# A change to a kernel

A Trainium2 kernel in Tile. Each change is traced through the code before it is run; then its result is given, and at the end why.

## The inputs

The reference program's inputs, by name, type and shape:

~~~text
L0_attn_x: float32 [2, 1024, 128]
L0_attn_Wg_w: float32 [128, 128]
L0_attn_Wg_b: float32 [128]
L0_attn_Wr_w: float32 [128, 128]
L0_attn_Wr_b: float32 [128]
L0_attn_Wk_w: float32 [128, 128]
L0_attn_Wk_b: float32 [128]
L0_attn_Wv_w: float32 [128, 128]
L0_attn_Wv_b: float32 [128]
L0_attn_Wo_w: float32 [128, 128]
L0_attn_Wo_b: float32 [128]
L0_attn_mg: float32 [128]
L0_attn_mr: float32 [128]
L0_attn_mk: float32 [128]
L0_attn_mv: float32 [128]
L0_attn_w: float32 [16, 8]
L0_attn_u: float32 [16, 8]
L0_ffn_Wqkv: float32 [6, 128, 3072]
L0_ffn_q_scale: float32 [6, 64]
L0_ffn_k_scale: float32 [6, 64]
L0_ffn_Wo: float32 [6, 1024, 128]
L0_ffn_ln_g: float32 [6, 128]
L0_ffn_ln_b: float32 [6, 128]
L0_ffn_W1: float32 [6, 128, 682]
L0_ffn_b1: float32 [6, 682]
L0_ffn_W2: float32 [6, 341, 128]
L0_ffn_b2: float32 [6, 128]
L0_c: float32 [2, 128]
L0_wmod: float32 [128, 768]
L1_attn_w_qkv: float32 [3072, 128]
L1_attn_w_out: float32 [128, 1024]
L1_attn_rel_bias: float32 [255, 16]
L1_ffn_gate_w: float32 [128, 8]
L1_ffn_w1: float32 [8, 128, 512]
L1_ffn_b1: float32 [8, 512]
L1_ffn_w2: float32 [8, 512, 128]
L1_ffn_b2: float32 [8, 128]
L1_c: float32 [2, 128]
L1_wmod: float32 [128, 768]
~~~

## The kernel

This version passes the check below. Parts that the changes do not touch are left out, as marked.

~~~python
from contextlib import ExitStack
import numpy as np
import concourse.bass as bass
import concourse.tile as tile
from concourse import mybir
F32 = mybir.dt.float32
AF = mybir.ActivationFunctionType
ALU = mybir.AluOpType
AX = mybir.AxisListType
PSUM = bass.MemoryType.PSUM
B, N, D = 2, 1024, 128
T = B * N
SEG = 512
NSEG = T // SEG
PER_B = N // SEG
TT = SEG // 128
# ... lines 17 to 19 left out
NP = H // 2
# ... lines 21 to 28 left out
G0, GD = 16, 8
E = 8
F1 = 512
NREL = 255
NKT = N // 128
# ... lines 34 to 40 stand in the diff
C_B2 = C_LNB + DEPTH
C_B1 = C_B2 + DEPTH
C_C0 = C_B1 + DEPTH * 6
C_C1 = C_C0 + B
C_EB1 = C_C1 + B
# ... lines 46 to 49 left out
NTT = N // 128
NCONST = K_TAB + 4 * NTT * DH
class WindowStep:
    def __init__(self, layer, seg, first):
        self.layer, self.seg, self.first, self.start = layer, seg, first, seg % PER_B == 0
# ... lines 55 to 59 left out
        self.step, self.t, self.before = step, t, before
class Net:
# ... lines 62 to 75 left out
    def psum(self, es, name, singles, doubles):
        self.ps1 = None
        if singles:
            self.ps1 = es.enter_context(
                self.tc.tile_pool(name=f"{name}_ps1", bufs=singles, space=PSUM)
            )
        if doubles:
            self.ps2 = es.enter_context(
                self.tc.tile_pool(name=f"{name}_ps2", bufs=doubles, space=PSUM)
# ... lines 85 to 96 left out
    def get(self, pool, shape, tag, bufs=None):
        self.n += 1
        return pool.tile(shape, F32, tag=tag, name=f"{tag}{self.n}", bufs=bufs)
    def col(self, i, rows=128):
        return self.cols[:rows, i : i + 1]
    def transposed(self, parts):
        ps = self.bank()
        for i, part in enumerate(parts):
# ... lines 105 to 107 left out
    def turn_table_loads(self):
        home = self.ctx.enter_context(
            self.tc.tile_pool(name="rel_turned", bufs=1, space=bass.MemoryType.DRAM)
        )
        self.rel = home.tile([H, 512], F32, tag="rel", name="rel_turned")
# ... lines 113 to 119 left out
        return self.get(pool, [128, H, DH], tag, bufs=bufs).rearrange("p h d -> p (h d)")
# ... lines 121 to 124 left out
    def modulation(self, which, wm, s):
        nc = self.nc
        ps = self.bank()
        for j in range(6):
            nc.tensor.matmul(
                ps[:, j * B : (j + 1) * B], wm[:, j * D : (j + 1) * D], s, start=True, stop=True
            )
        mod = self.const.tile([128, 6, B], F32, tag=f"mod{which}", name=f"mod{which}")
        nc.vector.tensor_copy(mod.rearrange("p j b -> p (j b)"), ps[:, : 6 * B])
# ... lines 134 to 136 left out
    def clamped_gates(self, mod):
        nc = self.nc
        for j in (2, 5):
            g = mod[:, j]
            size = self.small([128, B], "gsize")
# ... lines 142 to 144 left out
            sign = self.small([128, B], "gsign")
            nc.vector.tensor_scalar(sign, g, 0.0, 2.0, ALU.is_ge, ALU.mult)
            nc.vector.scalar_tensor_tensor(g, sign, -1.0, size, ALU.add, ALU.mult)
    def recurrence_loads(self):
# ... lines 149 to 166 left out
        self.load_attention(self.steps[0])
        return wm, self.load_modulation(1)
    def silu(self):
        nc = self.nc
        c = self.cols[:, C_C0 : C_C0 + 2 * B]
        s = self.small([128, 2 * B], "silu")
# ... lines 173 to 175 left out
    def recurrence_weights(self):
# ... lines 177 to 188 left out
        for w, m in ((self.w_now, mix), (self.w_old, rest)):
            nc.gpsimd.tensor_tensor(
                w, self.w_sq[:, :4], m.unsqueeze(2).to_broadcast([128, 4, D]), ALU.mult
# ... lines 192 to 197 left out
    def centred_by_two(self, out, blocks, mv, rstd, less):
        for i in range(TT):
            src = blocks[:, i * 128 : (i + 1) * 128]
            if i % 2 == 0:
                self.nc.vector.tensor_scalar(
                    out[:, i], src, mv[:, i, 0:1], rstd[:, i : i + 1], ALU.subtract, ALU.mult
                )
            else:
                self.nc.scalar.activation(
                    out[:, i], src, AF.Identity, bias=less[:, i : i + 1], scale=rstd[:, i : i + 1]
# ... lines 208 to 216 left out
    def rec_h(self, s, xn):
        b, i = s // PER_B, s % PER_B
        ps = self.transposed([xn[:, k] for k in range(TT)])
# ... lines 220 to 226 left out
    def rec_mixed(self, ps, j, s):
        b, i = s // PER_B, s % PER_B
# ... lines 229 to 232 left out
        else:
            mm(ps[:, 1:], old, h[:, : SEG - 1], start=False, stop=False)
            mm(ps[:, 0:1], old, h[:, N - 1 :], start=False, stop=True)
    def banks(self, n):
        if self.ps1 is not None:
            return [self.bank() for _ in range(n)]
        ps = self.two()
        return [ps[:, i] for i in range(n)]
    def rec_keys(self, s):
        ps = self.banks(2)
# ... lines 243 to 246 left out
        (ps,) = self.banks(1)
# ... lines 248 to 251 left out
        self.nc.scalar.activation(kv, ps, AF.Identity, bias=self.col(C_BK))
    def rec_values(self, s, ps=None):
# ... lines 254 to 257 left out
    def rec_scanned(self, s):
        nc = self.nc
        b, i = s // PER_B, s % PER_B
        ps = kv = self.rec_ps.pop(s)
# ... lines 262 to 265 left out
        if i < PER_B - 1:
# ... lines 267 to 270 left out
        (ps,) = self.banks(1)
# ... lines 272 to 276 left out
        (ps,) = self.banks(1)
        self.rec_mixed(ps, 0, s)
        g = self.gate[s] = self.get(self.work, [128, SEG], tag, bufs=bufs)
        self.nc.scalar.activation(g, ps, AF.Sigmoid, bias=self.col(C_BG))
    def mean_matrices(self):
        nc = self.nc
        heads = self.ident.rearrange("p (g c) -> p g c", c=GD)
        own = self.small([128, G0], "own_head")
        nc.vector.tensor_reduce(own, heads, AX.X, ALU.add)
        nc.vector.tensor_scalar(
            self.head_mean.rearrange("p (g c) -> p g c", c=GD),
            own.unsqueeze(2).to_broadcast([128, G0, GD]),
# ... lines 289 to 292 left out
        nc.vector.tensor_tensor(self.less_head, self.ident, self.head_mean, ALU.subtract)
# ... lines 294 to 298 left out
        (ps,) = self.banks(1)
        nc.tensor.matmul(ps, self.less_head, self.rw[s], start=True, stop=True)
# ... lines 301 to 304 left out
        (ps,) = self.banks(1)
        nc.tensor.matmul(ps, mean, self.kv[s], start=True, stop=True)
        nc.scalar.activation(ps, ps, AF.Ln, bias=self.eps)
        nc.scalar.activation(ps, ps, AF.Exp, scale=-0.5)
# ... lines 309 to 313 left out
    def rec_residual(self, s):
        nc = self.nc
        b = s // PER_B
        (ps,) = self.banks(1)
# ... lines 318 to 321 left out
        nc.scalar.activation(x, ps, AF.Identity, bias=self.out_bias[:, b : b + 1])
    def rec_out(self, s):
        nc = self.nc
        b = s // PER_B
        (ps,) = self.banks(1)
# ... lines 327 to 329 left out
    def first_centred(self, s):
        nc = self.nc
        b = s // PER_B
        (ps,) = self.banks(1)
        nc.tensor.matmul(ps, self.less_all, self.x1[s], start=True, stop=True)
        nc.scalar.activation(self.kv[s], ps, AF.Square)
        nc.scalar.mul(self.rw[s], ps, self.mod0[:, 4, b : b + 1])
    def first_deviation(self, s):
        self.deviation_of(s, self.all_mean.to_broadcast([128, 128]))
    def first_scaled(self, s, st=None):
        nc = self.nc
        b = s // PER_B
# ... lines 342 to 352 left out
    def opening(self, es, tiles):
        nc = self.nc
        first, own, other, late = 0, 1, PER_B, PER_B + 1
        zero, one, two = tiles[:3]
# ... lines 357 to 366 left out
        self.h = [px[:, b * N : (b + 1) * N] for b in range(B)]
        self.rec_moments(first)
        self.rec_moments(own)
        self.rec_deviations(first)
        normed = self.rec_centred(first)
        self.mod0 = self.modulation(0, wm0, silu[:, :B])
        self.rec_deviations(own)
        self.rec_h(first, normed)
        normed = self.rec_centred(own)
        self.rec_h(own, normed)
        self.rec_moments(other)
        self.rec_deviations(other)
        normed_other = self.rec_centred(other)
        self.rec_moments(late)
        self.mean_matrices()
        self.rec_keys(first)
        self.rec_deviations(late)
        normed_late = self.rec_centred(late)
# ... lines 385 to 388 left out
        self.prepare_pads(self.steps[0])
# ... lines 390 to 413 left out
        self.steps[0].weights = self.loaded[0]
# ... lines 415 to 489 left out
    def plan_windows(self, es, depth=DEPTH):
        self.wp = es.enter_context(self.tc.tile_pool(name="win_w", bufs=1, side="left"))
        self.right = ExitStack()
        self.wp_right = self.right.enter_context(
            self.tc.tile_pool(name="win_w_right", bufs=1, side="right")
        )
        self.order = [b * PER_B + i for i in range(PER_B) for b in range(B)]
        self.rot = [None, None]
        self.steps = [
            WindowStep(layer, s, k == 0) for layer in range(depth) for k, s in enumerate(self.order)
        ]
# ... lines 501 to 507 left out
    def first_block(self):
        tc = self.tc
        with ExitStack() as es:
            self.work = es.enter_context(tc.tile_pool(name="win", bufs=2, side="left"))
            self.work_right = self.right.enter_context(
                tc.tile_pool(name="win_right", bufs=2, side="right")
            )
            self.x1, self.x2, self.inputs = {}, {}, {}
            tiles, at = [], {}
# ... lines 517 to 522 left out
            engines = {
# ... lines 524 to 535 left out
    def window_end(self, tiles):
        second, last = tiles[-2:]
# ... lines 538 to 541 left out
        for st in self.steps[-4:-2]:
# ... lines 543 to 596 left out
    def window_pipeline(self, tiles):
# ... lines 598 to 600 left out
        for n in range(len(tiles)):
            now, next_, after, third = (tile_at(n + i) for i in range(4))
            last, second, before = (tile_at(n - i) for i in range(1, 4))
# ... lines 604 to 701 left out
        ps = self.two()
# ... lines 703 to 718 left out
        st.weights, wv, self.wo = self.loaded
        ps = self.two()
# ... lines 721 to 760 left out
        st.y = self.inputs[st.layer, st.seg]
# ... lines 762 to 764 left out
        nc, work = self.nc, self.work_right
        before = None if st.start else self.step_of[st.layer, st.seg - 1]
# ... lines 767 to 774 left out
    def rotary(self, st, a):
        nc = self.nc
        if st.seg < PER_B:
            rot = self.rot[a] = self.get(self.work_right, [128, 2, TT, DH], f"rot{a}")
            t0 = (st.seg % PER_B) * TT
            half = DH // 2
            sc = self.scales[:, a, st.layer]
            for kind in range(2):
# ... lines 783 to 785 left out
                for lo, width, other in ((0, DH, 0),) if kind == 0 else ((0, half, half), (half, half, 0)):
                    nc.gpsimd.tensor_tensor(
                        rot[:, kind, :, lo : lo + width],
                        tab[:, :, lo : lo + width],
                        sc[:, other : other + width].unsqueeze(1).to_broadcast([128, TT, width]),
                        ALU.mult,
                    )
        st.rot[a] = self.rot[a]
    def projected(self, x, a, ps=None):
        self.n += 1
        if a == 0:
            x.qk, x.sq = [None, None], [None, None]
# ... lines 798 to 813 left out
    def rotated(self, x, a, ps):
# ... lines 815 to 818 left out
        dst = x.qk[a] = self.get(self.work_right, [128, H, DH], f"qk{a}", bufs=3)
        nc.vector.tensor_tensor(
            dst,
            ps.rearrange("p a (h d) -> p (a h) d", d=DH),
            cos.unsqueeze(1).to_broadcast([128, H, DH]),
# ... lines 824 to 826 left out
        nc.vector.tensor_tensor(
            x.turned,
            halves[:, :, ::-1],
            sin.rearrange("p (e d) -> p e d", e=2).unsqueeze(1).to_broadcast([128, H, 2, half]),
            ALU.mult,
        )
    def summed(self, x, a):
        self.nc.vector.tensor_reduce(x.ss[:, a], x.sq[a], AX.X, ALU.add)
    def added(self, x, a):
        self.nc.gpsimd.tensor_tensor(
            x.qk[a], x.qk[a], x.turned.rearrange("p h e d -> p h (e d)"), ALU.add
# ... lines 838 to 843 left out
    def scaled(self, x, a, engine):
        engine.tensor_tensor(
            x.qk[a], x.qk[a], x.inv[:, a].unsqueeze(2).to_broadcast([128, H, DH]), ALU.mult
# ... lines 847 to 854 left out
    def heads(self, x):
        nc = self.nc
        x.qT = self.get(self.work_right, [128, NP, 128], "qT", bufs=1)
        for a, dst in ((0, x.qT), (1, x.kT[:, :, WIN:])):
            ps = self.two()
            flat = x.qk[a].rearrange("p h d -> p (h d)")
# ... lines 861 to 872 left out
        ps = x.scores = self.two()
# ... lines 874 to 885 left out
    def biased(self, x):
        nc = self.nc
        m = K_MASK + (KEYS if x.step.start and x.t == 0 else 0)
        mask = self.fixed[:, m : m + KEYS].unsqueeze(1).to_broadcast([128, H, KEYS])
# ... lines 890 to 895 left out
    def less_maximum(self, x):
        self.nc.gpsimd.tensor_tensor(
            x.p, x.p, x.max.unsqueeze(2).to_broadcast([128, H, KEYS]), ALU.subtract
# ... lines 899 to 901 left out
    def normalized(self, x):
# ... lines 903 to 906 left out
        nc.gpsimd.tensor_tensor(
            x.p, x.p, den.unsqueeze(2).to_broadcast([128, H, KEYS]), ALU.mult
# ... lines 909 to 911 left out
        ps = self.two()
# ... lines 913 to 924 left out
    def mixed_tokens(self, x):
        nc = self.nc
        x.px = self.get(self.work, [128, 4, H, BLK], "px", bufs=1)
        pairs = x.mixed = [self.two() for _ in range(2)]
        for old in range(2):
            for blk in range(4):
                r = slice(blk * BLK, (blk + 1) * BLK)
                nc.tensor.matmul(
                    pairs[blk // 2][:, blk % 2].rearrange("p (h q) -> p h q", q=BLK),
# ... lines 934 to 972 left out
        ps = self.two()
# ... lines 974 to 977 left out
        st.xn = self.get(self.work, [128, TT, 128], "wn_xn", bufs=1)
# ... lines 979 to 981 left out
        st.rstd = self.rstd(st.moments)
        st.less = self.small([128, TT], "wn_less")
# ... lines 984 to 997 left out
        st.w1, st.w2 = self.glu_weights
        st.hn = self.get(self.work, [128, SEG], "xf", bufs=2)
        self.scaled_features(st.xn, st.hn, self.col(C_LNG + st.layer), self.col(C_LNB + st.layer))
        st.u = []
    def glu_hidden(self, st, j):
# ... lines 1003 to 1005 left out
        ps = self.two()
# ... lines 1007 to 1014 left out
        st.u.append(u)
    def glu_outputs(self, st):
        nc = self.nc
        ps = self.two()
        for j, (f0, fn) in enumerate(FF_CHUNKS):
# ... lines 1020 to 1025 left out
    def second_block_opened(self):
        nc, io, tc = self.nc, self.io, self.tc
        def pool(name, bufs):
            return self.right.enter_context(tc.tile_pool(name=name, bufs=bufs, side="right"))
        self.right = self.ctx.enter_context(ExitStack())
        self.mw, self.moe = pool("moe_w", 1), pool("moe", 2)
        self.pieces, self.routed, self.ew = [], {}, {}
        self.right = self.ctx.enter_context(ExitStack())
        self.aw, self.att = pool("att_w", 1), pool("att", 2)
# ... lines 1035 to 1038 left out
        self.ah = [self.get(self.att, [128, N], "ah") for _ in range(B)]
        self.aqk, self.av = {}, {}
        self.load_routing()
    def first_norms(self, i):
        self.norm_pieces(self.x2[i], self.ah[0][:, i * SEG : (i + 1) * SEG], 1, 0, 0)
# ... lines 1044 to 1047 left out
    def second_block(self):
        tc = self.tc
        ET = mybir.EngineType
        engines = {ET.PE, ET.DVE, ET.Activation}
        with ExitStack() as es:
            self.disp = es.enter_context(tc.tile_pool(name="dispatch", bufs=1, side="left"))
            self.homes = es.enter_context(
                tc.tile_pool(name="dispatch_dram", bufs=1, space=bass.MemoryType.DRAM)
            )
            self.dispatch_tables()
            self.choice, self.plan, self.share, self.gathered, self.early = {}, {}, {}, {}, {}
            self.heads_out = es.enter_context(tc.tile_pool(name="att_out", bufs=1, side="left"))
            with ExitStack() as at:
# ... lines 1061 to 1067 stand in the diff
            self.rows = es.enter_context(tc.tile_pool(name="moe_rows", bufs=2, side="left"))
            rest = es.enter_context(tc.tile_pool(name="moe_rest", bufs=2, side="left"))
            self.psh = es.enter_context(tc.tile_pool(name="moe_psh", bufs=3, space=PSUM))
            self.onehot = lambda: self.get(rest, [128, N], "onehot", bufs=2)
            with tc.manual_schedule(engines=engines | {ET.SP}):
                self.experts(rest)
    def next_piece(self):
        if self.pieces:
            self.pieces.pop(0)()
    def attention(self, work):
        nc = self.nc
        tiles = [(b, c, t) for b in range(B) for c in range(NP) for t in range(NKT)]
        probs, turned = {}, {}
        qk, v = self.aqk, self.av
        oT = {}
        for n in range(len(tiles) + 3):
# ... lines 1084 to 1086 left out
            if n < len(tiles):
                b, c, t = tiles[n]
                scores = self.attention_scores(qk[b, c], t)
                if t >= NKT - 2:
                    self.attention_biased(qk[b, c], scores, t)
                negs = self.attention_maxima(scores)
            if before:
                second = self.attention_transposes(work, before[1], nc.vector.tensor_copy)
                turned[n - 2] = first, second
            if n < len(tiles):
                probs[n] = self.attention_probs(work, scores, negs)
            if last:
                lb, lc, lt = tiles[n - 3]
                if lc == 0 and lt == 0:
                    oT[lb] = self.get(self.heads_out, [128, NP, N], "aoT", bufs=1)
                self.attention_outputs(v[lb, lc], oT[lb], lc, lt, last)
            self.next_piece()
            if n >= len(tiles):
                self.next_piece()
            if last and lc == NP - 1 and lt % TT == TT - 1:
# ... lines 1107 to 1112 stand in the diff
                    qk[coming] = self.attention_qk(*coming)
                else:
                    v[coming] = self.attention_v(*coming)
            if n < len(tiles) and (b, c, t) == (0, NP - 3, 0):
                for i in range(PER_B):
                    self.norm_pieces(self.x2[PER_B + i], self.ah[1][:, i * SEG : (i + 1) * SEG], 1, 0, 1)
    def attention_qk(self, b, c):
        nc, h = self.nc, self.ah[b]
        out = []
        for a, tag in ((0, "aq"), (1, "ak")):
            ps = self.two_banks()
            for i in range(PER_B):
# ... lines 1125 to 1131 left out
            t = self.get(self.att, [128, N], tag)
# ... lines 1133 to 1137 left out
            out.append(t)
        return *out, [self.relative_bias(2 * c + par) for par in range(2)]
    def attention_v(self, b, c):
        nc, h = self.nc, self.ah[b]
        ps = self.two_banks()
# ... lines 1143 to 1150 left out
        v = self.get(self.att, [128, NKT, 128], "av")
        nc.scalar.copy(v.rearrange("p (a t) d -> p a (t d)", a=2), ps)
        return v
    def relative_bias(self, head):
        nc = self.nc
        t = self.get(self.att, [128, 3 * 128], "abias", bufs=4)
# ... lines 1157 to 1165 stand in the diff
        tok = slice(t * 128, (t + 1) * 128)
        scores = [self.two_banks() for _ in range(2)]
        for j in range(2):
            for par in range(2):
# ... lines 1170 to 1174 left out
    def attention_biased(self, qk, scores, t):
        f0, width = (128, 256) if t == NKT - 1 else (128, 128)
        for ps, bias in zip(scores, qk[2]):
            first = ps[:, 0, 0:width]
            self.nc.vector.tensor_tensor(first, first, bias[:, f0 : f0 + width][:, ::-1], ALU.add)
    def attention_maxima(self, scores):
        negs = []
        for ps in scores:
            neg = self.small([128, 1], "a_neg")
            self.nc.vector.tensor_reduce(neg, ps, AX.XY, ALU.max, negate=True)
            negs.append(neg)
        return negs
    def attention_probs(self, work, scores, negs):
        nc = self.nc
        probs = []
        for ps, neg in zip(scores, negs):
            p = self.get(work, [128, N], "ap", bufs=6)
# ... lines 1192 to 1197 left out
            probs.append(p)
# ... lines 1199 to 1201 left out
        ps = self.two_banks()
# ... lines 1203 to 1218 left out
    def attention_projected(self, seg, oT):
        nc = self.nc
        b, i = seg // PER_B, seg % PER_B
        ps = self.bank()
# ... lines 1223 to 1226 left out
        self.x3 = self.get(self.stream, [128, SEG], "x", bufs=NSEG + 1)
        nc.vector.scalar_tensor_tensor(self.x3, ps, self.mod1[:, 2, b : b + 1], self.x2[seg], ALU.mult, ALU.add)
    def norm_pieces(self, src, out, scale, bias, b, keep=None, home=None):
        nc, mod, st = self.nc, self.mod1, {}
        def tokens():
            ps = self.transposed([src[:, i * 128 : (i + 1) * 128] for i in range(TT)])
            xn = st["xn"] = keep if keep is not None else self.get(self.moe, [128, TT, 128], "ln_xn", bufs=2)
            nc.scalar.copy(xn.rearrange("p i d -> p (i d)"), ps)
        def moments():
            mv = st["mv"] = self.small([128, TT, 2], "ln_mv")
            for i in range(TT):
                one = self.small([128, 6], "ln_st")
                nc.vector.bn_stats(one, st["xn"][:, i])
                nc.vector.bn_aggr(mv[:, i], one)
        def centred():
            rstd = self.small([128, TT], "ln_rstd")
            nc.scalar.activation(rstd, st["mv"][:, :, 1], AF.Ln, bias=self.eps)
            nc.scalar.activation(rstd, rstd, AF.Exp, scale=-0.5)
            less = self.small([128, TT], "ln_less")
            nc.gpsimd.tensor_tensor(less, st["mv"][:, :, 0], rstd, ALU.mult)
            nc.gpsimd.tensor_scalar(less, less, -1.0, 1.0, ALU.mult, ALU.mult)
            xc = st["xc"] = self.get(self.moe, [128, TT, 128], "ln_xc", bufs=2)
            for i in range(TT):
                nc.scalar.activation(
                    xc[:, i],
                    st["xn"][:, i],
                    AF.Identity,
                    bias=less[:, i : i + 1],
# ... lines 1255 to 1261 stand in the diff
                out, ps, AF.Identity, bias=mod[:, bias, b : b + 1], scale=mod[:, scale, b : b + 1]
            )
        self.pieces += [tokens, moments, centred, scaled]
    def load_routing(self):
# ... lines 1266 to 1270 left out
    def spread_gates(self):
        nc = self.nc
        self.gates = self.get(self.mw, [128, B, D], "gates")
        for b in range(B):
            ps = self.bank()
            nc.tensor.matmul(
                ps[:, :D],
                self.mod1[:, 5, b : b + 1].to_broadcast([128, 128]),
# ... lines 1279 to 1283 left out
    def dispatch_tables(self):
        nc, io = self.nc, self.io
        self.count = self.get(self.disp, [128, 128], "count")
# ... lines 1287 to 1289 left out
        self.firsts = self.get(self.disp, [128, ROWS + 1], "firsts")
        nc.gpsimd.iota(
            self.firsts, [[128, ROWS + 1]], base=0, channel_multiplier=0, allow_small_or_imprecise_dtypes=True
        )
        self.pair = self.get(self.disp, [128, 2 * NKT], "pair")
        nc.gpsimd.iota(
            self.pair, [[128, 2 * NKT]], base=1, channel_multiplier=1, allow_small_or_imprecise_dtypes=True
        )
        self.spare = self.get(self.disp, [128, ROWS], "spare")
        nc.gpsimd.iota(
            self.spare,
            [[128, ROWS]],
            base=2 * N + 1,
# ... lines 1303 to 1305 left out
        self.ones = self.get(self.disp, [128, 128], "ones")
        nc.gpsimd.memset(self.ones, 1.0)
        self.earlier = self.get(self.disp, [128, 128], "earlier")
        nc.vector.tensor_scalar(self.earlier, self.count, self.pair[:, 0:1], 0.0, ALU.subtract, ALU.is_ge)
        def home(name, shape):
            return self.homes.tile(shape, F32, tag=name, name=name)
        self.table = home("expert_rows", [E, 128, EW])
# ... lines 1313 to 1315 left out
                out=self.table[e, :, F1 : 2 * F1].rearrange("p (c d) -> p c d", d=D),
                in_=io["ew2"][e].rearrange("(c p) d -> p c d", p=128),
            )
        nc.sync.dma_start(
# ... lines 1320 to 1351 stand in the diff
        def moments():
            nc.vector.tensor_copy(tokens.rearrange("p i d -> p (i d)"), st["ps"])
            mv = st["mv"] = self.small([128, TT, 2], "ln_mv")
            for i in range(TT):
                one = self.small([128, 6], "ln_st")
                nc.vector.bn_stats(one, tokens[:, i])
                nc.vector.bn_aggr(mv[:, i], one)
        def deviations():
            rstd = st["rstd"] = self.small([128, TT], "ln_rstd")
            nc.scalar.activation(rstd, st["mv"][:, :, 1], AF.Ln, bias=self.eps)
            nc.scalar.activation(rstd, rstd, AF.Exp, scale=-0.5)
        def centred():
            rstd, less = st["rstd"], self.small([128, TT], "ln_less")
            nc.vector.scalar_tensor_tensor(less, st["mv"][:, :, 0], -1.0, rstd, ALU.mult, ALU.mult)
            xc = st["xc"] = self.get(self.moe, [128, TT, 128], "ln_xc", bufs=2)
            for i in range(TT):
# ... lines 1368 to 1374 stand in the diff
        return dict(turned=turned, moments=moments, deviations=deviations, centred=centred, scaled=scaled)
    def dispatch(self, b):
        nc, st = self.nc, {}
        sel, cw = self.choice[b]
        pool = self.disp
        def get(shape, name, dtype=F32):
            self.n += 1
            return pool.tile(shape, dtype, tag=name, name=f"{name}{self.n}", bufs=1)
        def summed():
# ... lines 1384 to 1387 left out
        def counted():
            ps = st["ps"] = self.bank()
            flat = [x.rearrange("p t e -> p (t e)") for x in (sel, st["upto"])]
            nc.tensor.matmul(ps[:, : NKT * E], self.earlier, flat[0], start=True, stop=False)
# ... lines 1392 to 1396 left out
        def placed():
            ps = st["ps"]
            over = get([128, E, NKT], "over")
            nc.vector.tensor_tensor(
                over,
                ps[:, NKT * E : NKT * E + E].unsqueeze(2).to_broadcast([128, E, NKT]),
                self.firsts[:, :NKT].unsqueeze(1).to_broadcast([128, E, NKT]),
# ... lines 1404 to 1409 left out
            nc.vector.tensor_tensor(below, tri, used.unsqueeze(1).to_broadcast([128, E, E]), ALU.mult)
            first = get([128, E], "first")
            nc.vector.tensor_reduce(first, below, AX.X, ALU.add)
            own = st["own"] = get([128, NKT, E], "own")
            nc.vector.scalar_tensor_tensor(
                own,
                first.unsqueeze(1).to_broadcast([128, NKT, E]),
# ... lines 1417 to 1419 left out
                ALU.add,
            )
            nc.vector.tensor_tensor(own, own, sel, ALU.mult)
            slot = st["slot"] = get([128, 2, NKT], "slot")
# ... lines 1424 to 1429 stand in the diff
            nc.vector.tensor_tensor(
                done,
                end.unsqueeze(1).to_broadcast([128, ROWS, E]),
                self.count[:, :ROWS].unsqueeze(2).to_broadcast([128, ROWS, E]),
                ALU.is_le,
            )
            ended = get([128, ROWS], "ended")
            nc.vector.tensor_reduce(ended, done, AX.X, ALU.add)
# ... lines 1438 to 1443 stand in the diff
            nc.vector.tensor_tensor(
                past,
                slot.unsqueeze(2).to_broadcast([128, 2 * NKT, ROWS + 1]),
                self.firsts.unsqueeze(1).to_broadcast([128, 2 * NKT, ROWS + 1]),
                ALU.is_ge,
            )
            row = get([128, 2 * NKT], "row")
            nc.vector.tensor_reduce(row, past[:, :, 1:], AX.X, ALU.add)
            place = st["place"] = get([128, 2 * NKT], "place")
            nc.vector.scalar_tensor_tensor(place, row, -128.0, slot, ALU.mult, ALU.add)
            ids = st["ids"] = get([128, 2 * NKT, ROWS], "ids")
            nc.vector.tensor_tensor(ids, past[:, :, :ROWS], past[:, :, 1:], ALU.subtract)
            pair = self.pair.unsqueeze(2).to_broadcast([128, 2 * NKT, ROWS])
            nc.vector.tensor_tensor(ids, ids, pair, ALU.mult)
        def hot(c):
            h = self.onehot().rearrange("p (t f) -> p t f", f=128)
            nc.vector.tensor_tensor(
                h,
                st["place"][:, c * NKT : (c + 1) * NKT].unsqueeze(2).to_broadcast([128, NKT, 128]),
                self.count.unsqueeze(1).to_broadcast([128, NKT, 128]),
# ... lines 1464 to 1466 left out
        def listed():
            ps = st["list"] = self.bank()
            for i in range(2 * NKT):
                nc.tensor.matmul(
                    ps[:, :ROWS],
                    st["hot", i // NKT][:, i % NKT],
                    st["ids"][:, i],
                    start=i == 0,
                    stop=i == 2 * NKT - 1,
# ... lines 1476 to 1492 stand in the diff
            nc.vector.tensor_tensor(
                own, own, slot[:, 1].unsqueeze(2).to_broadcast([128, NKT, E]), ALU.is_equal
            )
            nc.vector.tensor_tensor(own, own, cw, ALU.mult)
            nc.vector.tensor_reduce(share[:, 1], own, AX.X, ALU.add)
            nc.vector.tensor_tensor(own, cw, own, ALU.subtract)
            nc.vector.tensor_reduce(share[:, 0], own, AX.X, ALU.add)
            self.share[b] = share
        return dict(
# ... lines 1502 to 1507 stand in the diff
            listed=listed,
            numbered=numbered,
            shared=shared,
        )
    def routing(self, h, sel, cw):
        nc, work = self.nc, self.moe
# ... lines 1514 to 1525 left out
        def chosen():
            other = lg.unsqueeze(2).to_broadcast([128, TT, E, E])
            own = lg.unsqueeze(3).to_broadcast([128, TT, E, E])
            above = self.get(work, [128, TT, E, E], "above", bufs=1)
            nc.vector.tensor_tensor(above, other, own, ALU.is_gt)
            same = self.get(work, [128, TT, E, E], "same", bufs=1)
            nc.vector.tensor_tensor(same, other, own, ALU.is_equal)
            tri = self.fixed[:, K_TRI : K_TRI + E * E].unsqueeze(1).to_broadcast([128, TT, E * E])
# ... lines 1534 to 1538 left out
        def exponentials():
            mx = self.small([128, TT], "r_max")
            nc.vector.tensor_reduce(mx, lg, AX.X, ALU.max)
            nc.vector.tensor_tensor(cw, lg, mx.unsqueeze(2).to_broadcast([128, TT, E]), ALU.subtract)
            nc.scalar.activation(cw, cw, AF.Exp)
        def weights():
# ... lines 1545 to 1548 left out
            nc.vector.tensor_tensor(cw, cw, den.unsqueeze(2).to_broadcast([128, TT, E]), ALU.mult)
# ... lines 1550 to 1552 left out
        st = {}
# ... lines 1554 to 1564 left out
    def experts(self, work):
        order = [(b, j) for b in range(B) for j in range(ROWS)]
        feats, hidden, weights = {}, {}, dict(self.early)
        gathered, loads = self.gathered, len(self.early)
        norm, route = self.late
        slots = self.dispatch(1)
        steps = self.late_steps(work, norm, route, slots)
# ... lines 1572 to 1578 stand in the diff
                feats[n] = self.row_features(work, order[n][0], gathered.pop(order[n]))
            if 0 <= n - 2 < len(order):
                hidden[n - 2] = self.row_hidden(work, feats.pop(n - 2), weights[n - 2])
            if 0 <= n - 4 < len(order):
# ... lines 1583 to 1591 stand in the diff
    def late_steps(self, work, norm, route, slots):
        steps = {}
        def at(n, *what):
            steps.setdefault(n, []).extend(what)
        at(0, norm["turned"])
        at(1, norm["moments"])
        at(2, norm["deviations"])
        at(4, norm["centred"])
        at(5, norm["scaled"])
# ... lines 1601 to 1611 stand in the diff
        at(26, route["weights"], slots["shared"])
        for i in range(PER_B):
            acc = self.routed[PER_B + i][1] = self.get(work, [128, TT, D], "acc1", bufs=PER_B)
            turned, biases = self.bias_pieces(self.choice[1][1][:, i * TT : (i + 1) * TT], acc)
            at(27 + 3 * i, turned)
            at(28 + 3 * i, biases)
            at(29 + 3 * i, lambda i=i: self.token_base(work, PER_B + i))
        pairs = {}
        def load(t):
            pairs[t] = self.pairs_loaded(work, 0, t)
        for t in range(NKT):
            at(36 + t // 2, lambda t=t: load(t))
# ... lines 1624 to 1640 stand in the diff
            engines={mybir.EngineType.SP},
            min_val=0,
            max_val=E - 1,
            skip_runtime_bounds_check_because="the expert is clamped",
        )
        w = self.get(work, [128, EW], "row_w", bufs=bufs)
        nc.sync.dma_start(out=w, in_=self.table[bass.ds(e, 1)].rearrange("o p c -> (o p) c"))
        return w
    def row_features(self, work, b, x):
        nc = self.nc
        ps = self.bank()
# ... lines 1652 to 1660 left out
        ps = self.psh.tile([128, 512], F32, tag="hid", name=f"hid{self.n}")
# ... lines 1662 to 1674 left out
    def row_outputs(self, work, b, j, hid, w):
        nc = self.nc
        ps = self.bank()
        for c in range(F1 // 128):
            nc.tensor.matmul(
                ps[:, :D],
                hid[:, c],
                w[:, F1 + c * D : F1 + (c + 1) * D],
# ... lines 1683 to 1696 stand in the diff
        gate = self.gates[:, seg // PER_B].unsqueeze(1).to_broadcast([128, TT, D])
        nc.vector.tensor_tensor(acc, acc, gate, ALU.mult)
        nc.vector.tensor_tensor(acc, acc, tokens, ALU.add)
# ... lines 1700 to 1713 stand in the diff
        seg, i = b * PER_B + t // TT, t % TT
        acc = self.routed[seg][1]
        for c in range(2):
            nc.vector.scalar_tensor_tensor(
# ... lines 1718 to 1729 left out
def _shape_consts():
    f = np.float32
    c = np.zeros((128, NCONST), f)
# ... lines 1733 to 1743 left out
    t = np.arange(N, dtype=f)
# ... lines 1745 to 1747 left out
    power = ((t - f(N // 2)) / f(WIN // 2)).astype(f)
# ... lines 1749 to 1757 left out
def _layout(v):
# ... lines 1759 to 1763 left out
    b1 = np.zeros((DEPTH, 2, 3 * 128), z)
# ... lines 1765 to 1798 left out
def kernel(**inputs):
# ... lines 1800 to 1813 left out
    return r.results[0]["out_0"].reshape(B, N, D)
~~~

## The check

Each version is built for the chip and then run in the instruction-level simulator with its race detector on. The run must end, and the outputs must be finite and agree with the reference within bounds. A version can fail by a data race, a semaphore race, a deadlock, NaN or inf, wrong values, a read of memory that it has not written, or a refusal by the build. The simulator fills memory that was never written with NaN and refuses most reads of bytes that still belong to an earlier tile. Tile gives a tile its slot at its first write; tiles of one tag take their slots in the order in which the code first writes them, while other ready work may be reordered; a deadlock over slots is found when the kernel is built.

## Change 1, to the kernel above

~~~diff
--- before.py
+++ after.py
@@ -34,7 +34,6 @@
 NEG = -3e38
 ROWS = 2 * NKT + E - 1
 EW = 2 * F1 + F1 // 128
-GATHER = 13
 C_MG, C_MR, C_MK, C_MV, C_BG, C_BR, C_BK, C_BV, C_BO, C_W, C_U = range(11)
 C_LNG = 11
 C_LNB = C_LNG + DEPTH
@@ -1061,7 +1060,7 @@
                 self.psum(at, "two", 0, 4)
                 work = at.enter_context(tc.tile_pool(name="att_left", bufs=2, side="left"))
                 self.onehot = lambda: self.get(work, [128, N], "ap", bufs=6)
-                with tc.manual_schedule(engines=engines):
+                with tc.manual_schedule(engines=engines | {ET.Pool}):
                     self.attention(work)
             self.right.close()
             self.psum(es, "moe", 5, 0)
@@ -1107,6 +1106,10 @@
                 seg = lb * PER_B + lt // TT
                 self.attention_projected(seg, oT[lb])
                 self.expert_tokens(seg)
+            if n == 1:
+                self.biases_less(qk[0, 0])
+            if n < len(tiles) and t == 6 and n + NKT - t < len(tiles):
+                self.biases_less(qk[tiles[n + NKT - t][:2]])
             if n < len(tiles) and t in (3, 5) and n + NKT - t < len(tiles):
                 coming = tiles[n + NKT - t][:2]
                 if t == 3:
@@ -1157,9 +1160,12 @@
         nc.sync.dma_start(
             out=t, in_=bass.AP(self.rel.tensor, head * 512 + 1, [[1, 128], [1, 3 * 128]])
         )
-        r = self.get(self.att, [128, 3 * 128], "abiasr", bufs=4)
-        nc.gpsimd.tensor_tensor(r, t, t[:, 0:1].to_broadcast([128, 384]), ALU.subtract)
-        return r
+        return t
+    def biases_less(self, qk):
+        for i, t in enumerate(qk[2]):
+            r = self.get(self.att, [128, 3 * 128], "abiasr", bufs=4)
+            self.nc.gpsimd.tensor_tensor(r, t, t[:, 0:1].to_broadcast([128, 384]), ALU.subtract)
+            qk[2][i] = r
     def attention_scores(self, qk, t):
         nc = self.nc
         q, k, _ = qk
@@ -1255,7 +1261,7 @@
                     scale=rstd[:, i : i + 1],
                 )
             if home is not None:
-                nc.sync.dma_start(out=home, in_=xc)
+                self.centred[home] = xc
         def scaled():
             ps = self.transposed([st["xc"][:, i] for i in range(TT)])
             nc.scalar.activation(
@@ -1320,32 +1326,40 @@
             out=self.table[:, :, 2 * F1 :].rearrange("e p c -> p e c"),
             in_=self.cols[:, C_EB1 : C_EB1 + E * 4].rearrange("p (e c) -> p e c", e=E),
         )
-        self.centred_rows = [home(f"centred{b}", [N, D]) for b in range(B)]
-        self.puts = [[], []]
+        self.slot_rows = [home(f"slot_rows{b}", [ROWS * 128, D]) for b in range(B)]
+        zeros = self.disp.tile([128, ROWS, D], F32, tag="slots0_0", name="zeros", bufs=1)
+        nc.gpsimd.memset(zeros, 0.0)
+        for rows in self.slot_rows:
+            nc.sync.dma_start(
+                out=rows.rearrange("(j p) d -> p j d", p=128),
+                in_=zeros,
+            )
+        self.puts, self.sends, self.centred = [[], []], [[], []], {}
         self.pair_rows = [home(f"outputs{b}", [2 * N + ROWS * 128, D]) for b in range(B)]
     def expert_tokens(self, seg):
         b, i = seg // PER_B, seg % PER_B
         tokens = self.get(self.moe, [128, TT, D], "x_tok", bufs=NSEG)
         h = self.get(self.moe, [128, SEG], "mh", bufs=1)
-        rows = self.centred_rows[b][i * SEG : (i + 1) * SEG].rearrange("(i p) d -> p i d", p=128)
         if i == 0:
             self.choice[b] = [self.get(self.disp, [128, NKT, E], f"{n}{b}") for n in ("sel", "cw")]
         sel, cw = (c[:, i * TT : (i + 1) * TT] for c in self.choice[b])
         route = self.routing(h, sel, cw)
         self.routed[seg] = [tokens, None]
         if seg == NSEG - 1:
-            self.late = self.late_norm(self.x3, h, b, tokens, rows), route
+            self.late = self.late_norm(self.x3, h, b, tokens), route
             return
-        self.norm_pieces(self.x3, h, 4, 3, b, keep=tokens, home=rows)
+        self.norm_pieces(self.x3, h, 4, 3, b, keep=tokens, home=(b, i))
         self.pieces += [route[k] for k in ("logits", "exponentials", "chosen", "weights")]
         if b == 0:
             acc = self.routed[seg][1] = self.get(self.moe, [128, TT, D], "macc", bufs=PER_B)
             self.pieces += self.bias_pieces(cw, acc)
         if b == 0 and i == PER_B - 1:
             steps = self.dispatch(b)
-            order = "summed counted placed split hot0 hot1 listed numbered shared".split()
-            self.pieces += [steps[k] for k in order] + [self.first_rows]
-    def late_norm(self, src, out, b, tokens, rows):
+            self.pieces += [steps[k] for k in ("summed", "counted", "placed")]
+            self.pieces += [lambda i=i: steps["sent"](i) for i in range(2 * NKT)]
+            self.pieces += [steps[k] for k in "split hot0 hot1 listed numbered shared".split()]
+            self.pieces.append(self.first_rows)
+    def late_norm(self, src, out, b, tokens):
         nc, mod, st = self.nc, self.mod1, {}
         def turned():
             st["ps"] = self.transposed([src[:, i * 128 : (i + 1) * 128] for i in range(TT)])
@@ -1368,7 +1382,7 @@
                 nc.vector.tensor_scalar(
                     xc[:, i], tokens[:, i], rstd[:, i : i + 1], less[:, i : i + 1], ALU.mult, ALU.add
                 )
-            nc.sync.dma_start(out=rows, in_=xc)
+            self.centred[b, PER_B - 1] = xc
         def scaled():
             ps = self.transposed([st["xc"][:, i] for i in range(TT)])
             nc.vector.tensor_scalar(out, ps, mod[:, 4, b : b + 1], mod[:, 3, b : b + 1], ALU.mult, ALU.add)
@@ -1424,6 +1438,8 @@
             nc.vector.tensor_reduce(slot[:, 1], own, AX.X, ALU.max)
             nc.vector.tensor_reduce(slot[:, 0], own, AX.X, ALU.add)
             nc.vector.tensor_tensor(slot[:, 0], slot[:, 0], slot[:, 1], ALU.subtract)
+            index = st["index"] = get([128, 2, NKT], f"index{b}", mybir.dt.uint32)
+            nc.vector.tensor_copy(index, slot)
             end = get([128, E], "end")
             nc.vector.tensor_tensor(end, first, used, ALU.add)
             done = get([128, ROWS, E], "done")
@@ -1438,6 +1454,15 @@
             expert = get([128, ROWS], f"expert{b}", mybir.dt.int32)
             nc.vector.tensor_scalar(expert, ended, E - 1.0, None, ALU.min)
             st["expert"] = expert
+        def sent(i):
+            c, t = i % 2, i // 2
+            put = nc.gpsimd.indirect_dma_start(
+                self.slot_rows[b],
+                bass.IndirectOffsetOnAxis(st["index"][:, c, t : t + 1], axis=0),
+                self.centred[b, t // TT][:, t % TT],
+                None,
+            )
+            self.put(self.sends[b], put)
         def split():
             slot = st["slot"].rearrange("p c t -> p (c t)")
             past = get([128, 2 * NKT, ROWS + 1], "past")
@@ -1476,17 +1501,11 @@
                 )
         def numbered():
             ps = st["list"][:, :ROWS]
-            pair = get([128, ROWS], "pairs")
-            nc.vector.tensor_scalar(pair, ps, -1.0, 0.0, ALU.add, ALU.max)
-            second = get([128, ROWS], "second")
-            nc.vector.tensor_scalar(second, pair, float(N), float(N), ALU.is_ge, ALU.mult)
-            tokens = get([128, ROWS], f"tokens{b}", mybir.dt.uint32)
-            nc.vector.tensor_tensor(tokens, pair, second, ALU.subtract)
             spare = get([128, ROWS], "spares")
             nc.vector.scalar_tensor_tensor(spare, ps, 0.5, self.spare, ALU.is_lt, ALU.mult)
             homes = get([128, ROWS], f"homes{b}", mybir.dt.uint32)
             nc.vector.scalar_tensor_tensor(homes, ps, -1.0, spare, ALU.add, ALU.add)
-            self.plan[b] = st["expert"], tokens, homes
+            self.plan[b] = st["expert"], homes
         def shared():
             own, slot = st["own"], st["slot"]
             share = get([128, 2, NKT], f"share{b}")
@@ -1502,6 +1521,7 @@
             summed=summed,
             counted=counted,
             placed=placed,
+            sent=sent,
             split=split,
             hot0=lambda: hot(0),
             hot1=lambda: hot(1),
@@ -1572,7 +1592,7 @@
         while self.pieces:
             self.next_piece()
         for n in range(len(order) + 4):
-            while loads < min(len(order), n + 8) and order[loads][0] in self.plan:
+            while loads < min(len(order), n + 10) and order[loads][0] in self.plan:
                 weights[loads] = self.row_weights(self.rows, *order[loads])
                 loads += 1
             if n < len(order):
@@ -1583,9 +1603,6 @@
                 self.row_outputs(work, *order[n - 4], hidden.pop(n - 4), weights.pop(n - 4))
             for step in steps.get(n, ()):
                 step()
-            j = n - GATHER
-            if 0 <= j < ROWS:
-                gathered[1, j] = self.slots_gathered(self.rows, 1, j, 20)
         loaded = [self.pairs_loaded(work, 1, t) for t in range(NKT)]
         for t in range(NKT):
             self.token_sums(work, 1, t, loaded[t])
@@ -1601,11 +1618,13 @@
         at(6, route["logits"])
         at(7, route["chosen"], slots["summed"])
         at(8, slots["counted"])
-        at(9, slots["placed"], slots["split"])
-        at(10, slots["hot0"])
-        at(11, slots["hot1"])
-        at(12, slots["listed"])
-        at(13, slots["numbered"])
+        at(9, slots["placed"], *(lambda i=i: slots["sent"](i) for i in range(2 * NKT)))
+        at(11, slots["split"])
+        at(12, slots["hot0"])
+        at(13, slots["hot1"])
+        at(14, slots["listed"])
+        at(15, slots["numbered"])
+        at(21, lambda: self.rows_loaded(work, 1, 0, 6), lambda: self.rows_loaded(work, 1, 6, ROWS))
         for i in range(PER_B):
             at(16 + i, lambda i=i: self.token_base(work, i))
         at(24, route["exponentials"])
@@ -1624,17 +1643,29 @@
             at(40 + t // 2, lambda t=t: self.token_sums(work, 0, t, pairs[t]))
         return steps
     def first_rows(self):
-        for j in range(ROWS):
-            self.gathered[0, j] = self.slots_gathered(self.disp, 0, j)
+        self.rows_loaded(self.disp, 0, 0, ROWS)
         for j in range(2):
             self.early[j] = self.row_weights(self.disp, 0, j, 2)
-    def slots_gathered(self, work, b, j, bufs=ROWS):
-        x = self.get(work, [128, D], "slots", bufs=bufs)
-        self.nc.gpsimd.indirect_dma_start(
-            x, None, self.centred_rows[b], bass.IndirectOffsetOnAxis(self.plan[b][1][:, j : j + 1], axis=0)
-        )
-        return x
-    def row_weights(self, work, b, j, bufs=8):
+    def rows_loaded(self, pool, b, j0, j1):
+        self.n += 1
+        x = pool.tile([128, j1 - j0, D], F32, tag=f"slots{b}_{j0}", name=f"slots{self.n}", bufs=1)
+        rows = self.slot_rows[b][j0 * 128 : j1 * 128].rearrange("(j p) d -> p j d", p=128)
+        self.after(self.nc.sync.dma_start(out=x, in_=rows), self.sends[b])
+        for j in range(j0, j1):
+            self.gathered[b, j] = x[:, j - j0]
+    def put(self, earlier, put):
+        for other in earlier:
+            self.tc.declare_no_dep(put.ins, other.ins, reason="their places differ")
+        earlier.append(put)
+    def after(self, load, puts):
+        for put in puts:
+            self.tc.add_manual_dep(
+                load.ins,
+                put.ins.name,
+                mybir.DependencyInfo(mybir.DependencyClass.Sync, mybir.DependencyReason.DATA),
+                reason="reads what all put",
+            )
+    def row_weights(self, work, b, j, bufs=10):
         nc = self.nc
         e = nc.values_load(
             self.plan[b][0][0:1, j : j + 1],
@@ -1683,14 +1714,12 @@
                 start=(c == 0),
                 stop=(c == F1 // 128 - 1),
             )
-        y = self.get(work, [128, D], "row_y", bufs=12)
+        y = self.get(work, [128, D], "row_y", bufs=24)
         nc.vector.tensor_tensor(y, ps[:, :D], self.gates[:, b], ALU.mult)
         put = nc.gpsimd.indirect_dma_start(
-            self.pair_rows[b], bass.IndirectOffsetOnAxis(self.plan[b][2][:, j : j + 1], axis=0), y, None
-        )
-        for other in self.puts[b]:
-            self.tc.declare_no_dep(put.ins, other.ins, reason="slots have homes of their own")
-        self.puts[b].append(put)
+            self.pair_rows[b], bass.IndirectOffsetOnAxis(self.plan[b][1][:, j : j + 1], axis=0), y, None
+        )
+        self.put(self.puts[b], put)
     def token_base(self, work, seg):
         nc = self.nc
         tokens, acc = self.routed[seg]
@@ -1700,14 +1729,7 @@
     def pairs_loaded(self, work, b, t):
         y = self.get(work, [128, 2, D], "pair_y", bufs=NKT)
         rows = self.pair_rows[b][: 2 * N].rearrange("(c t p) d -> t p c d", c=2, p=128)
-        load = self.nc.sync.dma_start(out=y, in_=rows[t])
-        for put in self.puts[b]:
-            self.tc.add_manual_dep(
-                load.ins,
-                put.ins.name,
-                mybir.DependencyInfo(mybir.DependencyClass.Sync, mybir.DependencyReason.DATA),
-                reason="reads what all rows put",
-            )
+        self.after(self.nc.sync.dma_start(out=y, in_=rows[t]), self.puts[b])
         return y
     def token_sums(self, work, b, t, y):
         nc = self.nc
~~~

### Trace

1. Hunks in order.
 - `GATHER` goes, with its uses.
 - The attention schedule adds `ET.Pool`.
 - `biases_less` runs at n == 1 and t == 6; tags "abias" and "abiasr", 4 slots each.
 - `norm_pieces` and `late_norm` keep `xc` (tag "ln_xc", 2 slots) in `self.centred`.
 - DRAM `slot_rows[b]`, [2944, 128], replaces `centred_rows`. It is zeroed from `zeros`, tag "slots0_0" in `disp`.
 - The pieces gain 16 `sent` calls; `index{b}` (uint32) is added and `tokens{b}` dropped.
 - `homes` becomes `plan[b][1]`.
 - Row-weight lookahead goes from n + 8 to n + 10, and "row_w" from 8 to 10 slots.
 - Late steps move; `rows_loaded` for b = 1 sits at step 21, on SP.
 - "row_y" goes from 12 to 24 slots. `put` and `after` wrap the old dependency code.

2. Bias rows. `relative_bias` returns `t`; the list in `qk[2]` is mutable, and `biases_less` overwrites its entries. For the first head pair it runs at n = 1, and `attention_biased` starts at t = NKT - 2 = 6. For a coming pair, `attention_qk` is called at t == 3 with index n + 5, and the subtraction at t == 6 with index n + 2. Both name the next pair's t = 0. Two tiles per pair against 4 slots is enough. Closed.

3. Does `xc` live until it is sent? For b = 0, segments 0 and 1 take both "ln_xc" slots. The next writer is segment 2's `centred`, queued in `self.pieces` behind all 16 `sent` pieces of b = 0. For b = 1, segment 2 and the late norm (step 4) hold the two slots until step 9, and no other writer comes between. Closed by the first-in order of `self.pieces.pop(0)()`.

4. Do the new pieces straddle the end of attention? `mixed_tokens` views a whole 512-column bank as "(h q)" with q = BLK. Four blocks over 128 tokens give BLK = 32, so H = 16 and NP = 8. Attention then has 128 tiles. Segment 0 adds 10 pieces at n = 62, assuming two from `bias_pieces`, as `turned, biases = self.bias_pieces(...)` shows. Segment 1 adds 10 + 3 + 16 + 6 + 1 = 36 at n = 66. These 46 are drained by about n = 108, before segment 2 adds 8 at n = 126. `first_rows` therefore runs inside attention, and `self.early` holds 2 entries when `experts` copies it. Closed.

5. The scatters. `index` is a uint32 copy of `slot`, and each put takes a [128, 1] column of offsets and a [128, 128] source in SBUF. It is issued from GpSimd, the engine the Trainium skill names for indirect DMAs. Its rule that indices in one DMA be unique holds if each token and choice has its own slot, as the slot counting intends. `declare_no_dep` removes put-to-put edges only. Does each put follow the zero fill? For b = 0, Pool keeps program order, and a wait by the first put is met on the issuing sequencer before later ones. For b = 1, `rows_loaded(self.disp, 0, ...)` reuses the slot of `zeros`, so it follows both zero stores. Row features read it on PE before the late `counted` matmuls that lead to `index`. Closed.

6. Space. "slots0_0" is 23 * 512 = 11776 bytes, equal to the old 23 tiles. In the expert phase "row_w" adds 2 * 4128 = 8256 (4112 padded to a multiple of 32), the old 20 "slots" free 10240, the new b = 1 tiles take 3072 + 8704 = 11776, and "row_y" adds 6144. That is 15936 bytes net. Several pools' tiles are left out, so the total cannot be formed.

7. Late order in Python. `placed` and the 16 sends are at step 9, `numbered` at 15, `rows_loaded` at 21. `gathered.pop((1, 0))` happens at n = 23, since order[23] = (1, 0). The keys exist and `sends[1]` is full at step 21. Names resolve.

8. SP's order in the expert phase, with `engines | {ET.SP}`: PE, DVE, Activation and SP all follow the code. Each trip n first runs `while loads < min(len(order), n + 10)`, then features of n, hidden of n - 2, outputs of n - 4, then the steps. "row_w" in `self.rows` has 10 slots, so load k needs the slot of load k - 10, free after `row_outputs` of k - 10, which reads `w[:, F1 + c * D : ...]` in trip k - 6.
 First trips: n = 0 loads 2 to 9, n = 1 loads 10, n = 2 loads 11; n = 3 loads 12, which waits for row 2's outputs in trip 6. Nothing SP owes to trips 3 to 6 lies behind it, since rows 3 to 6 already have weights and b = 0 features were loaded earlier.

9. Middle trips: does gating on the plan leave SP free at step 21? Index 23 belongs to b = 1 and waits for `self.plan[1]`, filled at step 15. Trip 16 loads 23, 24 and 25, and the lookahead has caught up. Trip 19 loads 28, trip 20 loads 29, trip 21 loads 30. Then the steps of trip 21 put both `rows_loaded(work, 1, ...)` DMAs on SP, behind loads 29 and 30.
 Load 29 needs the slot of row 19, whose outputs are in trip 23. Load 30 needs row 20's, whose outputs are in trip 24.

10. Can PE reach those outputs? Trip 23 starts with `self.row_features(work, order[n][0], gathered.pop(order[n]))` for (1, 0). Its body is partly left out, but it takes a PSUM bank with `ps = self.bank()` and its source is `x`, the tile that `rows_loaded` fills. Its PE work comes before `row_outputs` of row 19 in trip 23 and of row 20 in trip 24. So PE waits for the load of the b = 1 rows; SP cannot issue it before load 29, which waits for row 19's outputs; and those stand behind the waiting features on PE. The cycle closes.

11. Is there a way around it? SP is named in the manual schedule, so the rows cannot move ahead of load 29. Tiles of one tag are first written in code order, so load 29 cannot take another slot. The early two weights live in `disp` and do not change the distance of 10. The earlier arrangement gathered b = 1 rows on Pool, outside SP's line, and so had no such tie. For `pairs_loaded` the tie is harmless: trip 36 comes behind load 45, which needs row 35's outputs in trip 39, and the first sums are in trip 40.

12. Weighing. The scatters, the held `xc` and the bias move close; space stays open but shows no certain overrun. The cycle of SP load 29, PE outputs of row 19, PE features of row 23 and the SP load of b = 1 rows follows from fixed orders and is met on every schedule. The forecast is a deadlock, expected when the build assigns slots.

Verdict before the run: it deadlocks (chance of passing: 10 in 100).

### Result

The version deadlocked.

~~~text
DeadlockException: Deadlock detected!
Tile row_w5398_28220 (needed by I-28221, InstDMACopy from kernel.py::1678) is waiting for a slot of tag 'row_w' of pool 'moe_rows' (bufs=10); all of that tag's slots are held by row_w5319_27892, row_w5326_27921, row_w5337_27959, row_w5345_27990, row_w5368_28090, row_w5369_28095, row_w5370_28100, row_w5377_28131, row_w5384_28162, row_w5391_28191.
If the tiles on a line above must be live at the same time, raise bufs= for their tag or give some of them another tag.
  line 1833, in kernel: with tile.TileContext(nc) as tc:
~~~

## Trying a fix

Step 10's fault. `row_w5398` is load 29; the ten slots of `row_w` in `moe_rows` hold loads 19 to 28, from `row_w5319` to `row_w5391`. `rows_loaded` at 21 must stand before load 29 on SP, so at 19 or earlier; 18 leaves one trip.

~~~diff
--- before.py
+++ after.py
@@ -1625,5 +1625,5 @@
         at(14, slots["listed"])
         at(15, slots["numbered"])
-        at(21, lambda: self.rows_loaded(work, 1, 0, 6), lambda: self.rows_loaded(work, 1, 6, ROWS))
+        at(18, lambda: self.rows_loaded(work, 1, 0, 6), lambda: self.rows_loaded(work, 1, 6, ROWS))
         for i in range(PER_B):
             at(16 + i, lambda i=i: self.token_base(work, i))
~~~

The last weight load before step 18 is 27. It needs row 17's outputs, in trip 21, before the features of trip 23 on PE. The sixteen sends stand at step 9, so the rows' load has all its producers. Each new tile has its own tag, so space and slot counts stay as they were. The remaining risk is a race or wrong value in the scatters that the deadlock hid, or a space total resting on left-out lines. Chance of passing: 80 in 100.

The patched version passed the check.

The run confirms that moving the `rows_loaded` step from 21 to 18 clears the deadlock; it does not test step 19, named as the latest place, and the patched version was not run on a chip. The patch cures the fault for the check and keeps the whole change. Loads 28 to 30 now stand behind the rows' load on SP. Going back to `n + 8` with `bufs=10` kept is another place, by count and not run: load 28 would then be the last ahead of step 21, and it needs row 18's outputs, in trip 22. With `bufs=8` as well it would need row 20's outputs, in trip 24, and the cycle would remain.

## Why change 1 failed

The deciding rule is slot reuse in code order: a prefetch whose slot is still held stops everything behind it on SP, which the manual schedule keeps in code order. It comes from the message and the printed loop. The earlier kernel gathered the b = 1 rows on GpSimd, outside SP's order, so its weight prefetches could wait for a slot without holding back those rows.

On a chip. The build stops while the instructions are being ordered, so no program exists and nothing reaches a chip.

The trace in hindsight. Steps 8 to 10 decided it, and they hold. The body of `bias_pieces` is left out, but the line quoted in step 4 shows that it gives two pieces; step 10 relied on a partly left-out `row_features`. The space doubt of step 6 is settled, since the patched version keeps the same tiles and `bufs=10`. The bias rows, the scatters and the held `xc` stay as they were in the patched version.

To carry over. When a change puts a load on an in-order queue behind prefetches of a slotted tag, compute for the last prefetch ahead of it which trip frees its slot, and check whether the work that frees it must come, through any engine's order or any wait, after work that needs the new load.
